# How the Vector and GpSimd engines separate a semaphore wait from the instruction that follows it, in the attention and layer-norm hand-offs

A Trainium2 kernel in raw Bass, reviewed for correctness before it was run.

## The reference

~~~python
import numpy as np
import jax
import jax.numpy as jnp
def _softmax(x, axis=-1):
    return jax.nn.softmax(x, axis=axis)
def _gelu(x):
    return jax.nn.gelu(x, approximate=True)
def _silu(x):
    return jax.nn.silu(x)
def _sigmoid(x):
    return jax.nn.sigmoid(x)
def _layernorm(x, axis=-1, eps=1e-05):
    m = jnp.mean(x, axis=axis, keepdims=True)
    v = jnp.var(x, axis=axis, keepdims=True)
    return (x - m) / jnp.sqrt(v + eps)
def _scatter_add(tgt, idx, src, axis=0):
    return tgt.at[idx].add(src)
def _segment_sum(src, seg, n):
    return jax.ops.segment_sum(src, seg, n)
kernel_name = 'mk_xattn_seq_d2_seqx_r4_aa091e'
def setup_inputs(seed: int=0):
    np.random.seed(seed)
    _w = jnp.asarray
    def _rec_inputs():
        import jax
        import jax.numpy as jnp
        _rk = jax.random.key(seed)
        x = -0.0005207 + 1.001 * jax.random.normal(jax.random.fold_in(_rk, 1), (16, 256, 256), jnp.float32)
        _lenS = 256 - jax.random.randint(jax.random.fold_in(_rk, 7), (16,), 0, max(1, 256 // 4) + 1, jnp.int32)
        _lenS2 = 256 - jax.random.randint(jax.random.fold_in(_rk, 8), (16,), 0, max(1, 256 // 4) + 1, jnp.int32)
        _ctx_1024P = jax.random.normal(jax.random.fold_in(_rk, 11), (16, 16, 256), jnp.float32)
        _ctx_1024c = jax.random.dirichlet(jax.random.fold_in(_rk, 511), 0.3 * jnp.ones((16,), jnp.float32), (16, 256))
        _ctx_1024t = jnp.einsum('bsk,bkd->bsd', _ctx_1024c, _ctx_1024P)
        _ctx_1024t = _ctx_1024t * jax.lax.rsqrt(jnp.mean(jnp.square(_ctx_1024t)) + 1e-12) * 0.953939
        ctx_1024 = -0.000514642 + 1.00011 * (_ctx_1024t + 0.3 * jax.random.normal(jax.random.fold_in(_rk, 611), (16, 256, 256), jnp.float32))
        fside_Bx16xSxS2_0 = -1.47943e-05 + 1.00017 * jax.random.normal(jax.random.fold_in(_rk, 12), (16, 16, 256, 256), jnp.float32)
        return (x, ctx_1024, fside_Bx16xSxS2_0)
    x, ctx_1024, fside_Bx16xSxS2_0 = _rec_inputs()
    def _L0_xattn_setup():
        import jax, jax.numpy as jnp
        import numpy as np
        N_HEADS = 16
        D_MODEL = 256
        D_K = 64
        D_V = 64
        LN_EPS = 1e-06
        key = jax.random.key(seed)
        ks = jax.random.split(key, 16)
        B, L, D = (4, 128, D_MODEL)
        s = 1.0 / np.sqrt(D)
        return {'q': jax.random.normal(ks[0], (B, L, D), jnp.float32), 'k': jax.random.normal(ks[1], (B, L, D), jnp.float32), 'v': jax.random.normal(ks[2], (B, L, D), jnp.float32), 'bias': jax.random.normal(ks[3], (B, N_HEADS, L, L), jnp.float32), 'graph_attn_bias': jax.random.normal(ks[4], (B, N_HEADS, L, L), jnp.float32), 'wq': jax.random.normal(ks[5], (D, N_HEADS * D_K), jnp.float32) * s, 'bq': jnp.zeros((N_HEADS * D_K,), jnp.float32), 'wk': jax.random.normal(ks[6], (D, N_HEADS * D_K), jnp.float32) * s, 'bk': jnp.zeros((N_HEADS * D_K,), jnp.float32), 'wv': jax.random.normal(ks[7], (D, N_HEADS * D_V), jnp.float32) * s, 'bv': jnp.zeros((N_HEADS * D_V,), jnp.float32), 'wo': jax.random.normal(ks[8], (N_HEADS * D_V, D), jnp.float32) * s, 'bo': jnp.zeros((D,), jnp.float32), 'ln_g': jnp.ones((D,), jnp.float32), 'ln_b': jnp.zeros((D,), jnp.float32)}
    _L0_xattn_all = _L0_xattn_setup()
    _L0_xattn_in = {k: v for k, v in _L0_xattn_all.items() if k in ('wq', 'bq', 'wk', 'bk', 'wv', 'bv', 'wo', 'bo', 'ln_g', 'ln_b')}
    del _L0_xattn_all
    def _L1_xattn_setup():
        import jax, jax.numpy as jnp
        import numpy as np
        EPS = 1e-05
        def _layernorm(x, g, b):
            m = jnp.mean(x, axis=-1, keepdims=True)
            v = jnp.mean((x - m) ** 2, axis=-1, keepdims=True)
            return (x - m) / jnp.sqrt(v + EPS) * g + b
        def _mha(x, kv, Wq, Wk, Wv, mask, causal):
            m = mask[:, None]
            Q = jnp.einsum('bsd,hdk->bhsk', x, Wq) * m
            K = jnp.einsum('bsd,hdk->bhsk', kv, Wk) * m
            V = jnp.einsum('bsd,hdk->bhsk', kv, Wv) * m
            energy = jnp.einsum('bhsk,bhtk->bhst', Q, K)
            S = energy.shape[-1]
            lengths = jnp.sum(energy[:, :, 0, :] != 0, axis=-1)
            cols = jnp.arange(S)
            energy = jnp.where(cols[None, None, None, :] >= lengths[:, :, None, None], -jnp.inf, energy)
            if causal:
                energy = jnp.where(cols[None, :] > cols[:, None], -jnp.inf, energy)
            dk = Wq.shape[-1]
            score = jax.nn.softmax(energy / jnp.sqrt(jnp.asarray(dk, energy.dtype)), axis=-1)
            out = jnp.einsum('bhst,bhtk->bhsk', score, V) * m
            B, H, Sx, dkk = out.shape
            return out.transpose(0, 2, 1, 3).reshape(B, Sx, H * dkk)
        key = jax.random.key(seed)
        ks = jax.random.split(key, 20)
        B, S, D, H = (2, 512, 256, 16)
        dk = D // H
        sd = 0.02
        inp = {'x': jax.random.normal(ks[0], (B, S, D), jnp.float32), 'context': jax.random.normal(ks[1], (B, S, D), jnp.float32), 'Wq1': jax.random.normal(ks[2], (H, D, dk), jnp.float32) * sd, 'Wk1': jax.random.normal(ks[3], (H, D, dk), jnp.float32) * sd, 'Wv1': jax.random.normal(ks[4], (H, D, dk), jnp.float32) * sd, 'Wq2': jax.random.normal(ks[5], (H, D, dk), jnp.float32) * sd, 'Wk2': jax.random.normal(ks[6], (H, D, dk), jnp.float32) * sd, 'Wv2': jax.random.normal(ks[7], (H, D, dk), jnp.float32) * sd, 'ln1_g': jnp.ones((D,), jnp.float32), 'ln1_b': jnp.zeros((D,), jnp.float32), 'ln2_g': jnp.ones((D,), jnp.float32), 'ln2_b': jnp.zeros((D,), jnp.float32), 'ln3_g': jnp.ones((D,), jnp.float32), 'ln3_b': jnp.zeros((D,), jnp.float32), 'fc1_w': jax.random.normal(ks[8], (D, D), jnp.float32) * sd, 'fc1_b': jnp.zeros((D,), jnp.float32), 'fc2_w': jax.random.normal(ks[9], (D, D), jnp.float32) * sd, 'fc2_b': jnp.zeros((D,), jnp.float32)}
        return inp
    _L1_xattn_all = _L1_xattn_setup()
    _L1_xattn_in = {k: v for k, v in _L1_xattn_all.items() if k in ('Wq1', 'Wk1', 'Wv1', 'Wq2', 'Wk2', 'Wv2', 'ln1_g', 'ln1_b', 'ln2_g', 'ln2_b', 'ln3_g', 'ln3_b', 'fc1_w', 'fc1_b', 'fc2_w', 'fc2_b')}
    del _L1_xattn_all
    return {'x': x, 'ctx_1024': ctx_1024, 'fside_Bx16xSxS2_0': fside_Bx16xSxS2_0, 'L0_xattn_wq': _L0_xattn_in['wq'], 'L0_xattn_bq': _L0_xattn_in['bq'], 'L0_xattn_wk': _L0_xattn_in['wk'], 'L0_xattn_bk': _L0_xattn_in['bk'], 'L0_xattn_wv': _L0_xattn_in['wv'], 'L0_xattn_bv': _L0_xattn_in['bv'], 'L0_xattn_wo': _L0_xattn_in['wo'], 'L0_xattn_bo': _L0_xattn_in['bo'], 'L0_xattn_ln_g': _L0_xattn_in['ln_g'], 'L0_xattn_ln_b': _L0_xattn_in['ln_b'], 'L1_xattn_Wq1': _L1_xattn_in['Wq1'], 'L1_xattn_Wk1': _L1_xattn_in['Wk1'], 'L1_xattn_Wv1': _L1_xattn_in['Wv1'], 'L1_xattn_Wq2': _L1_xattn_in['Wq2'], 'L1_xattn_Wk2': _L1_xattn_in['Wk2'], 'L1_xattn_Wv2': _L1_xattn_in['Wv2'], 'L1_xattn_ln1_g': _L1_xattn_in['ln1_g'], 'L1_xattn_ln1_b': _L1_xattn_in['ln1_b'], 'L1_xattn_ln2_g': _L1_xattn_in['ln2_g'], 'L1_xattn_ln2_b': _L1_xattn_in['ln2_b'], 'L1_xattn_ln3_g': _L1_xattn_in['ln3_g'], 'L1_xattn_ln3_b': _L1_xattn_in['ln3_b'], 'L1_xattn_fc1_w': _L1_xattn_in['fc1_w'], 'L1_xattn_fc1_b': _L1_xattn_in['fc1_b'], 'L1_xattn_fc2_w': _L1_xattn_in['fc2_w'], 'L1_xattn_fc2_b': _L1_xattn_in['fc2_b']}
def reference(x, ctx_1024, fside_Bx16xSxS2_0, L0_xattn_wq, L0_xattn_bq, L0_xattn_wk, L0_xattn_bk, L0_xattn_wv, L0_xattn_bv, L0_xattn_wo, L0_xattn_bo, L0_xattn_ln_g, L0_xattn_ln_b, L1_xattn_Wq1, L1_xattn_Wk1, L1_xattn_Wv1, L1_xattn_Wq2, L1_xattn_Wk2, L1_xattn_Wv2, L1_xattn_ln1_g, L1_xattn_ln1_b, L1_xattn_ln2_g, L1_xattn_ln2_b, L1_xattn_ln3_g, L1_xattn_ln3_b, L1_xattn_fc1_w, L1_xattn_fc1_b, L1_xattn_fc2_w, L1_xattn_fc2_b):
    import jax
    import jax.numpy as jnp
    def _L0_xattn_ref(q, k, v, bias, graph_attn_bias, wq, bq, wk, bk, wv, bv, wo, bo, ln_g, ln_b):
        import jax, jax.numpy as jnp
        import numpy as np
        N_HEADS = 16
        D_MODEL = 256
        D_K = 64
        D_V = 64
        LN_EPS = 1e-06
        B, Lq, D = q.shape
        H, dk, dv = (N_HEADS, D_K, D_V)
        residual = q
        qh = (q @ wq + bq).reshape(B, Lq, H, dk).transpose(0, 2, 1, 3)
        kh = (k @ wk + bk).reshape(B, k.shape[1], H, dk).transpose(0, 2, 1, 3)
        vh = (v @ wv + bv).reshape(B, v.shape[1], H, dv).transpose(0, 2, 1, 3)
        scores = jnp.einsum('bhqd,bhkd->bhqk', qh / np.sqrt(dk).astype(qh.dtype), kh)
        scores = scores + bias + graph_attn_bias
        weights = jax.nn.softmax(scores, axis=-1)
        ctx = jnp.einsum('bhqk,bhkd->bhqd', weights, vh)
        ctx = ctx.transpose(0, 2, 1, 3).reshape(B, Lq, H * dv)
        out = ctx @ wo + bo + residual
        mu = jnp.mean(out, axis=-1, keepdims=True)
        var = jnp.var(out, axis=-1, keepdims=True)
        out = (out - mu) * jax.lax.rsqrt(var + LN_EPS) * ln_g + ln_b
        return out
    def _L1_xattn_ref(x, context, Wq1, Wk1, Wv1, Wq2, Wk2, Wv2, ln1_g, ln1_b, ln2_g, ln2_b, ln3_g, ln3_b, fc1_w, fc1_b, fc2_w, fc2_b):
        import jax, jax.numpy as jnp
        import numpy as np
        EPS = 1e-05
        def _layernorm(x, g, b):
            m = jnp.mean(x, axis=-1, keepdims=True)
            v = jnp.mean((x - m) ** 2, axis=-1, keepdims=True)
            return (x - m) / jnp.sqrt(v + EPS) * g + b
        def _mha(x, kv, Wq, Wk, Wv, mask, causal):
            m = mask[:, None]
            Q = jnp.einsum('bsd,hdk->bhsk', x, Wq) * m
            K = jnp.einsum('bsd,hdk->bhsk', kv, Wk) * m
            V = jnp.einsum('bsd,hdk->bhsk', kv, Wv) * m
            energy = jnp.einsum('bhsk,bhtk->bhst', Q, K)
            S = energy.shape[-1]
            lengths = jnp.sum(energy[:, :, 0, :] != 0, axis=-1)
            cols = jnp.arange(S)
            energy = jnp.where(cols[None, None, None, :] >= lengths[:, :, None, None], -jnp.inf, energy)
            if causal:
                energy = jnp.where(cols[None, :] > cols[:, None], -jnp.inf, energy)
            dk = Wq.shape[-1]
            score = jax.nn.softmax(energy / jnp.sqrt(jnp.asarray(dk, energy.dtype)), axis=-1)
            out = jnp.einsum('bhst,bhtk->bhsk', score, V) * m
            B, H, Sx, dkk = out.shape
            return out.transpose(0, 2, 1, 3).reshape(B, Sx, H * dkk)
        mask0 = 1.0 - jnp.all(x == 0, axis=2, keepdims=True).astype(x.dtype)
        z = _mha(x, x, Wq1, Wk1, Wv1, mask0, causal=True)
        x1 = _layernorm(x + z, ln1_g, ln1_b)
        mask1 = 1.0 - jnp.all(x1 == 0, axis=2, keepdims=True).astype(x1.dtype)
        z = _mha(x1, context, Wq2, Wk2, Wv2, mask1, causal=False)
        x2 = _layernorm(x1 + z, ln2_g, ln2_b)
        z = jnp.maximum(x2 @ fc1_w.T + fc1_b, 0.0) * mask0
        z = (z @ fc2_w.T + fc2_b) * mask0
        return _layernorm(x2 + z, ln3_g, ln3_b)
    x = _L0_xattn_ref(x, ctx_1024, ctx_1024, fside_Bx16xSxS2_0, fside_Bx16xSxS2_0, L0_xattn_wq, L0_xattn_bq, L0_xattn_wk, L0_xattn_bk, L0_xattn_wv, L0_xattn_bv, L0_xattn_wo, L0_xattn_bo, L0_xattn_ln_g, L0_xattn_ln_b)
    x = _L1_xattn_ref(x, ctx_1024, L1_xattn_Wq1, L1_xattn_Wk1, L1_xattn_Wv1, L1_xattn_Wq2, L1_xattn_Wk2, L1_xattn_Wv2, L1_xattn_ln1_g, L1_xattn_ln1_b, L1_xattn_ln2_g, L1_xattn_ln2_b, L1_xattn_ln3_g, L1_xattn_ln3_b, L1_xattn_fc1_w, L1_xattn_fc1_b, L1_xattn_fc2_w, L1_xattn_fc2_b)
    return x
_drawn_inputs = setup_inputs
def setup_inputs(seed=0):
    import zlib
    import numpy as np
    out = dict(_drawn_inputs(seed))
    spreads = {'L0_xattn_bq': (0.0, 0.1),
     'L0_xattn_bk': (0.0, 0.8),
     'L0_xattn_bv': (0.0, 0.1),
     'L0_xattn_bo': (0.0, 0.1),
     'L0_xattn_ln_g': (1.0, 0.2),
     'L0_xattn_ln_b': (0.0, 0.1),
     'L1_xattn_ln1_g': (1.0, 0.2),
     'L1_xattn_ln1_b': (0.0, 0.1),
     'L1_xattn_ln2_g': (1.0, 0.2),
     'L1_xattn_ln2_b': (0.0, 0.1),
     'L1_xattn_ln3_g': (1.0, 0.2),
     'L1_xattn_ln3_b': (0.0, 0.1),
     'L1_xattn_fc1_b': (0.0, 0.356),
     'L1_xattn_fc2_b': (0.0, 0.1)}
    factors = {'L1_xattn_Wq1': 8.0, 'L1_xattn_Wk1': 8.0, 'L1_xattn_Wq2': 8.0, 'L1_xattn_Wk2': 8.0}
    for name, (base, spread) in spreads.items():
        noise = np.random.default_rng([zlib.crc32(name.encode()), seed]).standard_normal(out[name].shape)
        drawn = base * np.exp(spread * noise) if base else spread * noise
        out[name] = jnp.asarray(drawn.astype(out[name].dtype))
    for name, factor in factors.items():
        out[name] = (out[name] * factor).astype(out[name].dtype)
    return out
~~~

## The kernel before

This version passed the check below.

Parts that the change does not touch are left out, as marked.

~~~python
from contextlib import ExitStack
import numpy as np
import concourse.bass as bass
from concourse import mybir
P = 128
F32 = mybir.dt.float32
F32R = mybir.dt.float32r
BF16 = mybir.dt.bfloat16
I32 = mybir.dt.int32
ALU = mybir.AluOpType
ACT = mybir.ActivationFunctionType
AX = mybir.AxisListType
BIG = 1.0e30
LN_EPS0 = 1e-6
LN_EPS1 = 1e-5
DVE_STEPS = 82
WORK = (["xT", "cT"] + [f"q{n}" for n in range(4)] + [f"k{n}" for n in range(4)] + [f"v{n}" for n in range(4)]
        + [f"pv{n}" for n in range(8)] + [f"ct{n}" for n in range(4)]
        + [f"a.{n}" for n in ("T", "q", "k", "e0", "len", "v", "mT", "pv0", "pv1", "z0", "z1")]
        + [f"b.{n}" for n in ("T", "cT", "q", "k", "e0", "len", "v", "mT", "pv0", "pv1", "z0", "z1")]
        + [f"f.{n}" for n in ("T", "h", "o")])
WORK_PER_BANK = len(WORK) // 2
assert len(WORK) == 2 * WORK_PER_BANK
def build(nc, x, ctx_in, fside, w0, vec0, w1, vec1, out):
    B, S, D = x.shape
    H = fside.shape[1]
    DK0 = 64
    DK1 = D // H
    C = D // P
    NP = H // 2
    E0 = H * DK0
    DV = DK0 + 1
    SPLIT = 3 * DK1
    assert S == 2 * P and C == 2 and H == 16 and DK1 == 16
    stack = ExitStack()
    with stack:
        def sb(name, shape, dt=F32):
            return stack.enter_context(nc.sbuf_tensor(name, shape, dt))
        def sem(name):
            return stack.enter_context(nc.semaphore(name))
        W0 = {n: [sb(f"w0{n}_{p}", [P, C, E0], F32R) for p in ("hi", "lo")] for n in "qkv"}
        Wo = [sb(f"w0o_{p}", [P, E0 // P, D], F32R) for p in ("hi", "lo")]
        W1 = {n: [sb(f"w1{n}_{p}", [P, C, D], F32R) for p in ("hi", "lo")] for n in w1}
        bv_col = sb("bv_col", [P, E0 // P])
        bv_parts = [sb(f"bv_{p}", [P, E0 // P], F32R) for p in ("hi", "lo")]
        rows = sb("rows", [P, len(vec1), D])
        row = {n: rows[:, k, :] for k, n in enumerate(vec1)}
        bq_col = sb("bq_col", [P, NP])
        bk_col = sb("bk_col", [P, NP])
        fb_col = sb("fb_col", [P, C])
        ident = sb("ident", [P, P])
        identb = sb("identb", [P, P], BF16)
        ones = sb("ones", [P, P])
        mask_q = sb("mask_q", [P, 2 * P], BF16)
        mask_k = sb("mask_k", [P, 2 * P], BF16)
        blk = sb("blk", [P, P])
        sel = sb("sel", [P, P // DK1])
        key_row = sb("key_row", [P, S])
        key_col = sb("key_col", [P, 2])
        neg_half = sb("neg_half", [P, 2])
        x_nat = sb("x_nat", [P, 2, D])
        c_nat = sb("c_nat", [P, 2, D])
        T1 = [sb(f"T1_{p}", [P, C, S], F32R) for p in ("hi", "lo")]
        T2 = [sb(f"T2_{p}", [P, C, S], F32R) for p in ("hi", "lo")]
        QZ0 = sb("QZ0", [P, 2, NP, S])
        KT0 = sb("KT0", [P, NP, S])
        V0 = sb("V0", [P, 2, H, DV])
        NR = 4
        ring = sb("ring", [P, NR, 2, 2, S])
        low = sb("low", [P, NR, 2, 2])
        PT = sb("PT", [P, 2, 2, 2, S])
        stage = sb("stage", [P, 2048])
        ctx_cat = stage[:, :].rearrange("p (h e) -> p h e", h=2)
        parts = stage[:, :].rearrange("p (w s g t) -> p w s g t", w=2, s=2, g=2)
        z_raw = stage[:, 0:4 * S].rearrange("p (u t) -> p u t", u=4)
        rec0 = sb("rec0", [P, 2, 2])
        cur = sb("cur", [P, 2, D])
        tmp = sb("tmp", [P, 2, D])
        K1 = x_nat[:, :, :]
        QS1 = sb("QS1", [P, NP, S], F32R)
        KS1 = sb("KS1", [P, NP, S], F32R)
        V1 = V0[:, :, :, 0:32]
        q0c = sb("q0c", [P, 2])
        k0c = sb("k0c", [P, 2])
        junk = tmp[:, 0, :]
        Q0blk = tmp[:, 1, :].rearrange("p (g c) -> p g c", g=2)
        drop = tmp[:, :, :].bitcast(I32)
        max_row = tmp[0:H, 0, :].bitcast(F32R)
        length = sb("length", [P, 2])
        sel_len = sb("sel_len", [P, H])
        keep = sb("keep", [P, 2, H])
        neg_max = sb("neg_max", [P, 2, H])
        mask0 = sb("mask0", [P, 2])
        mask1 = sb("mask1", [P, 2])
        rec1 = sb("rec1", [P, H])
        st = sb("st", [P, 2, 6])
        mv = sb("mv", [P, 2, 2])
        veps = sb("veps", [P, 2])
        rstd = sb("rstd", [P, 2])
        A = [stack.enter_context(nc.psum_tensor(f"A{n}", [P, 512], F32)) for n in range(2)]
        SC = [stack.enter_context(nc.psum_tensor(f"SC{n}", [P, 2, 2, S], F32)) for n in range(2)]
        W = [stack.enter_context(nc.psum_tensor(f"W{n}", [P, 512], F32)) for n in range(2)]
        A_USES = 3 * NP + 1
        weights_in = [sem(f"weights_in{n}") for n in range(2)]
        vectors_in = sem("vectors_in")
        hi_ready = sem("hi_ready")
        bv_step = sem("bv_step")
        bvo_full = sem("bvo_full")
        bo_ready = sem("bo_ready")
        split_ready = sem("split_ready")
        consts_ready = sem("consts_ready")
        pool_step = sem("pool_step")
        x_in = sem("x_in")
        c_in = sem("c_in")
        bias_in = [sem(f"bias_in{n}") for n in range(NR)]
        xb_ready = sem("xb_ready")
        work_full = [sem(f"work_full{n}") for n in range(2)]
        work_free = [sem(f"work_free{n}") for n in range(2)]
        a_full = [sem(f"a_full{n}") for n in range(2)]
        a_free = [sem(f"a_free{n}") for n in range(2)]
        shifted = sem("shifted")
        sc_full = sem("sc_full")
        exp_done = sem("exp_done")
        pv_done = sem("pv_done")
        stats_ready = sem("stats_ready")
        rstd_ready = sem("rstd_ready")
        norm_done = sem("norm_done")
        cm_ready = sem("cm_ready")
        q0_ready = sem("q0_ready")
        q0blk_ready = sem("q0blk_ready")
        len_ready = sem("len_ready")
        sel_ready = sem("sel_ready")
        k1_ready = sem("k1_ready")
        qhi_ready = sem("qhi_ready")
        khi_ready = sem("khi_ready")
        k_parts = sem("k_parts")
        scr_in = sem("scr_in")
        stacks_in = sem("stacks_in")
        v1_ready = sem("v1_ready")
        max_out = sem("max_out")
        max_in = sem("max_in")
        c_used = sem("c_used")
        ring_free = sem("ring_free")
        out_stored = sem("out_stored")
        dve_step = sem("dve_step")
        scratch = nc.dram_tensor("scratch", [2, 2, 2, P, S], F32).ap()
        max_scratch = nc.dram_tensor("max_scratch", [H, S], F32).ap()
        SCALE0 = 0.5 / float(DK0) ** 0.5
        SCALE1 = 1.0 / float(DK1) ** 0.5
        PV_DONES = NP - 2
        def work(name):
            n = WORK.index(name)
            return n % 2, n // 2
        def wait_work_free(eng, i, name):
            b, k = work(name)
            eng.wait_ge(work_free[b], i * WORK_PER_BANK + k)
            return W[b]
        def wait_work_full(eng, i, name):
            b, k = work(name)
            eng.wait_ge(work_full[b], i * WORK_PER_BANK + k + 1)
            return W[b]
        def wait_read(eng, i, name):
            b, k = work(name)
            eng.wait_ge(work_free[b], i * WORK_PER_BANK + k + 1)
        def part_wait(eng):
            eng.wait_ge(bo_ready, 1)
        def filled(ins, name):
            return ins.then_inc(work_full[work(name)[0]], 1)
        def freed(ins, name):
            return ins.then_inc(work_free[work(name)[0]], 1)
        bv_wide = [T[:, 0:4, :].rearrange("p j (e c) -> p (j e) c", e=2) for T in (QS1, KS1)]
        weight_list = ([(w0[n], W0[n]) for n in "qkv"] + [(w0["o"], Wo)] + [(w1[n], W1[n]) for n in w1])
        ring_flat = ring[:, :, :, :, :].rearrange("p n a b s -> p (n a b s)")
        STG = 2048
        def staging(n):
            cols = weight_list[n][0].shape[0] // P * weight_list[n][0].shape[1]
            return ring_flat[:, (n % 2) * STG:(n % 2) * STG + cols], cols
        block = stack.enter_context(nc.Block())
        @block.sync
        def _(sp):
            for n, (dram, _) in enumerate(weight_list):
                if n >= 2:
                    sp.wait_ge(split_ready, n - 1)
                dst, cols = staging(n)
                sp.dma_start(dst.rearrange("p (c n) -> p c n", n=dram.shape[1]),
                             dram.rearrange("(c p) n -> p c n", p=P)).then_inc(weights_in[n % 2], 16)
                if n == 0:
                    nvec = 0
                    for dst_v, src_v in [(bv_col[:, :], vec0["bv"].rearrange("(j r) -> r j", r=P)),
                                         (bq_col[:, :], vec0["bq"].rearrange("(j r) -> r j", r=P)),
                                         (bk_col[:, :], vec0["bk"].rearrange("(j r) -> r j", r=P)),
                                         (fb_col[:, :], vec0["fb"].rearrange("(j r) -> r j", r=P))] + [
                                             (row[m], vec1[m].partition_broadcast(P)) for m in vec1]:
                        sp.dma_start(dst_v, src_v, allow_slow_non_contiguous=True).then_inc(vectors_in, 16)
                        nvec += 1
            sp.wait_ge(split_ready, len(weight_list))
            with sp.Fori(0, B) as i:
                sp.wait_ge(v1_ready, 2 * i)
                sp.dma_start(x_nat[:, :, :], x[i].rearrange("(h p) d -> p h d", p=P)).then_inc(x_in, 16)
                sp.wait_ge(c_used, i)
                sp.dma_start(c_nat[:, :, :], ctx_in[i].rearrange("(h p) d -> p h d", p=P)).then_inc(c_in, 16)
                for p in range(NP):
                    if p < NR:
                        sp.wait_ge(ring_free, NP * i)
                    else:
                        sp.wait_ge(ring_free, NP * i + p - NR + 1)
                    sp.dma_start(ring[:, p % NR], fside[i, 2 * p:2 * p + 2].rearrange("a (h q) k -> q a h k", q=P))\
                        .then_inc(bias_in[p % NR], 16)
            sp.wait_ge(out_stored, 16 * B)
        @block.gpsimd
        def _(pool):
            g = nc.gpsimd
            n = [0]
            def step(ins):
                n[0] += 1
                ins.then_inc(pool_step, 1)
                pool.wait_ge(pool_step, n[0])
            step(g.memset(ones[:, :], 1.0))
            step(g.memset(ident[:, :], 0.0))
            step(g.affine_select(out=ident[:, :], in_=ident[:, :], compare_op=ALU.not_equal, fill=1.0,
                                 base=0, pattern=[[-1, P]], channel_multiplier=1))
            step(g.tensor_copy(identb[:, :], ident[:, :]))
            step(g.memset(mask_q[:, :], -BIG))
            step(g.memset(mask_k[:, :], -BIG))
            step(g.affine_select(out=mask_q[:, 0:P], in_=mask_q[:, 0:P], compare_op=ALU.is_gt, fill=0.0,
                                 base=0, pattern=[[1, P]], channel_multiplier=-1))
            step(g.affine_select(out=mask_k[:, P:2 * P], in_=mask_k[:, P:2 * P], compare_op=ALU.is_gt, fill=0.0,
                                 base=0, pattern=[[-1, P]], channel_multiplier=1))
            for t, inner in ((blk, [[0, DK1]]), (sel, [])):
                v = t[:, :].rearrange("p (j d) -> p j d", d=DK1) if inner else t[:, :]
                step(g.memset(t[:, :], 1.0 if inner else 1.0 / DK1))
                step(g.affine_select(out=v, in_=v, compare_op=ALU.is_ge, fill=0.0, base=0,
                                     pattern=[[-DK1, P // DK1]] + inner, channel_multiplier=1))
                step(g.affine_select(out=v, in_=v, compare_op=ALU.is_ge, fill=0.0, base=DK1 - 1,
                                     pattern=[[DK1, P // DK1]] + inner, channel_multiplier=-1))
            step(g.iota(drop[:, 0], [[1, S]], base=0, channel_multiplier=0))
            step(g.tensor_copy(key_row[:, :], drop[:, 0]))
            step(g.iota(drop[:, 0, 0:2], [[P, 2]], base=0, channel_multiplier=1))
            step(g.tensor_copy(key_col[:, :], drop[:, 0, 0:2]))
            step(g.memset(neg_half[:, :], -0.5))
            step(g.memset(QZ0[:, :, :, :], 0.0))
            step(g.memset(V0[:, :, :, DK0:DV], 1.0))
            pool.wait_ge(vectors_in, 16 * (4 + len(vec1)))
            g.tensor_scalar(bq_col[:, :], bq_col[:, :], SCALE0, 1.0, ALU.mult, ALU.mult).then_inc(consts_ready, 1)
            pool.wait_ge(bo_ready, 1)
            step(g.memset(KS1[:, :, :].bitcast(F32), 1.0))
            with pool.Fori(0, B) as i:
                wait_work_full(pool, i, "xT")
                for h in range(2):
                    ins = g.tensor_tensor(x_nat[:, h], x_nat[:, h], row["bo"], ALU.add)
                ins.then_inc(xb_ready, 1)
                for h in range(H):
                    pool.wait_ge(a_free[h % 2], A_USES * i + h // 2 + 1)
                    part_wait(pool)
                    for qh in range(2):
                        s = ring[:, (h // 2) % NR, h % 2, qh]
                        ins = g.tensor_scalar(s, s, -1.0, low[:, (h // 2) % NR, h % 2, qh:qh + 1], ALU.mult, ALU.add)
                    ins.then_inc(shifted, 1)
                def power(k, eps):
                    pool.wait_ge(stats_ready, 4 * i + k + 1)
                    part_wait(pool)
                    g.tensor_scalar(veps[:, :], mv[:, :, 1], eps, 1.0, ALU.add, ALU.mult).then_inc(pool_step, 1)
                    pool.wait_ge(pool_step, n[0] + 4 * i + k + 1)
                    g.tensor_tensor(rstd[:, :], veps[:, :], neg_half[:, :], ALU.pow).then_inc(rstd_ready, 1)
                def decoder(m):
                    pool.wait_ge(q0_ready, 2 * i + m + 1)
                    part_wait(pool)
                    for gr in range(2):
                        ins = g.tensor_scalar(Q0blk[:, gr], blk[:, :], q0c[:, gr:gr + 1], 1.0, ALU.mult, ALU.mult)
                    ins.then_inc(q0blk_ready, 1)
                power(0, LN_EPS0)
                decoder(0)
                power(1, LN_EPS1)
                decoder(1)
                power(2, LN_EPS1)
                power(3, LN_EPS1)
        @block.scalar
        def _(act):
            s = nc.scalar
            for n, (_, (hi, lo)) in enumerate(weight_list):
                act.wait_ge(weights_in[n % 2], 16 * (n // 2 + 1))
                src, cols = staging(n)
                s.activation(hi[:, :, :].rearrange("p c n -> p (c n)"), src, ACT.Copy).then_inc(hi_ready, 1)
            act.wait_ge(consts_ready, 1)
            with act.Fori(0, B) as i:
                for u in range(4):
                    w = wait_work_full(act, i, f"k{u}")
                    for v in range(2):
                        ins = s.activation(KT0[:, 2 * u + v], w[:, v * S:(v + 1) * S], ACT.Identity,
                                           bias=bk_col[:, 2 * u + v:2 * u + v + 1])
                    freed(ins, f"k{u}")
                for u in range(4):
                    w = wait_work_full(act, i, f"v{u}")
                    freed(s.activation(V0[:, u // 2, 8 * (u % 2):8 * (u % 2) + 8, 0:DK0],
                                       w[:, :].rearrange("p (h d) -> p h d", d=DK0), ACT.Copy), f"v{u}")
                def exps(layer, scale):
                    for p in range(NP):
                        act.wait_ge(sc_full, 3 * NP * i + NP * layer + p + 1)
                        if p >= 2 and layer == 0:
                            wait_work_full(act, i, f"pv{p - 2}")
                        elif p >= 2 and (p - 2) % 4 == 3:
                            wait_work_full(act, i, f"{'ab'[layer - 1]}.pv{(p - 2) // 4}")
                        elif p >= 2:
                            act.wait_ge(pv_done, PV_DONES * (2 * i + layer - 1) + p - 1 - (p - 1) // 4)
                        s.activation(PT[:, p % 2], SC[p % 2][:, :, :, :], ACT.Exp, scale=scale).then_inc(exp_done, 1)
                exps(0, 2.0)
                def decoder(m):
                    t = "ab"[m]
                    w = wait_work_full(act, i, f"{t}.q")
                    s.activation(parts[:, 0, 0].bitcast(F32R), w[:, :].rearrange("p (g t) -> p g t", g=2), ACT.Copy)\
                        .then_inc(qhi_ready, 1)
                    w = wait_work_full(act, i, f"{t}.k")
                    freed(s.activation(K1, w[:, :].rearrange("p (g t) -> p g t", g=2), ACT.Copy), f"{t}.k")
                    wait_read(act, i, f"{t}.q")
                    act.dma_start(scratch[0].rearrange("s g p t -> p s g t"), parts[:, 0]).then_inc(scr_in, 16)
                    act.wait_ge(k1_ready, 2 * i + m + 1)
                    s.activation(parts[:, 1, 0].bitcast(F32R), K1, ACT.Copy).then_inc(khi_ready, 1)
                    act.wait_ge(scr_in, 32 * (2 * i + m) + 16)
                    for gr in range(2):
                        for c, part in enumerate((0, 1, 0)):
                            act.dma_start(QS1[64 * gr + DK1 * c:64 * gr + DK1 * (c + 1)].bitcast(F32),
                                          scratch[0, part, gr].rearrange("(j d) t -> d j t", d=DK1))\
                                .then_inc(stacks_in, 16)
                    for r in range(2):
                        act.dma_start(QS1[64 * r + SPLIT:64 * r + SPLIT + 1].bitcast(F32),
                                      QZ0[DK0:DK0 + 1, 0]).then_inc(stacks_in, 16)
                    act.wait_ge(k_parts, 2 * i + m + 1)
                    act.dma_start(scratch[1].rearrange("s g p t -> p s g t"), parts[:, 1]).then_inc(scr_in, 16)
                    act.wait_ge(scr_in, 32 * (2 * i + m) + 32)
                    for gr in range(2):
                        for c, part in enumerate((0, 0, 1)):
                            act.dma_start(KS1[64 * gr + DK1 * c:64 * gr + DK1 * (c + 1)].bitcast(F32),
                                          scratch[1, part, gr].rearrange("(j d) t -> d j t", d=DK1))\
                                .then_inc(stacks_in, 16)
                    wait_read(act, i, f"{t}.mT")
                    act.dma_start(max_scratch, max_row.bitcast(F32)).then_inc(max_out, 16)
                    act.wait_ge(max_out, 16 * (2 * i + m + 1))
                    for gr in range(2):
                        act.dma_start(QS1[64 * gr + SPLIT:64 * gr + SPLIT + 1].bitcast(F32),
                                      max_scratch[NP * gr:NP * (gr + 1), :].unsqueeze(0)).then_inc(max_in, 16)
                    exps(1 + m, SCALE1)
                    for u in range(2):
                        w = wait_work_full(act, i, f"{t}.pv{u}")
                        freed(s.activation(z_raw[:, 2 * u:2 * u + 2], w[:, :].rearrange("p (v t) -> p v t", v=2),
                                                           ACT.Copy), f"{t}.pv{u}")
                decoder(0)
                decoder(1)
                act.wait_ge(norm_done, 4 * i + 4)
                act.dma_start(out[i].rearrange("(h p) d -> p h d", p=P), tmp[:, :, :]).then_inc(out_stored, 16)
        @block.vector
        def _(dve):
            v = nc.vector
            for n, (_, (hi, lo)) in enumerate(weight_list):
                src, cols = staging(n)
                dve.wait_ge(hi_ready, n + 1)
                v.tensor_tensor(lo[:, :, :].rearrange("p c n -> p (c n)"), src,
                                hi[:, :, :].rearrange("p c n -> p (c n)").bitcast(F32), ALU.subtract)\
                    .then_inc(split_ready, 1)
            dve.wait_ge(consts_ready, 1)
            v.tensor_copy(bv_parts[0][:, :], bv_col[:, :]).then_inc(bv_step, 1)
            dve.wait_ge(bv_step, 1)
            v.tensor_tensor(bv_parts[1][:, :], bv_col[:, :], bv_parts[0][:, :].bitcast(F32), ALU.subtract)\
                .then_inc(bv_step, 1)
            dve.wait_ge(bv_step, 2)
            for k in range(2):
                for j in range(E0 // P):
# ... lines 367 to 369 left out
            dve.wait_ge(bvo_full, 1)
            v.tensor_tensor(row["bo"], row["bo"], A[0][:, 0:D], ALU.add).then_inc(bo_ready, 1)
            STEPS = DVE_STEPS
            with dve.Fori(0, B) as i:
# ... lines 374 to 382 left out
                def layer_norm(src, k, gain, bias):
# ... lines 384 to 387 left out
                    for h in range(2):
                        ins = v.bn_aggr(mv[:, h], st[:, h])
                        if h == 0:
                            ins.then_inc(dve_step, 1)
                            done[0] += 1
                        else:
                            ins.then_inc(stats_ready, 1)
                    dve.wait_ge(dve_step, STEPS * i + done[0])
# ... lines 396 to 399 left out
                    for h in range(2):
                        step(v.tensor_tensor(src[:, h], src[:, h], row[gain], ALU.mult))
                    dst = tmp if k == 3 else cur
                    if k == 3:
                        dve.wait_ge(out_stored, 16 * i)
                    for h in range(2):
                        ins = v.tensor_tensor(dst[:, h], src[:, h], row[bias], ALU.add)
                        if h == 0:
                            ins.then_inc(dve_step, 1)
                            done[0] += 1
                        else:
                            ins.then_inc(norm_done, 1)
                    dve.wait_ge(dve_step, STEPS * i + done[0])
# ... lines 413 to 415 left out
                for u in range(4):
                    w = wait_work_full(dve, i, f"q{u}")[:, :].rearrange("p (v t) -> p v t", v=2)
                    for a in range(2):
                        r = slice(64 * a, 64 * a + 64)
                        ins = v.scalar_tensor_tensor(
                            QZ0[r, a, 2 * u:2 * u + 2], w[r], SCALE0,
                            bq_col[r, 2 * u:2 * u + 2].unsqueeze(2).broadcast_to([64, 2, S]), ALU.mult, ALU.add)
                    freed(ins, f"q{u}")
                def score(p):
                    slot = p % NR
                    dve.wait_ge(bias_in[slot], 16 * (NP // NR) * i + 16 * (p // NR) + 16)
                    for a in range(2):
                        dve.wait_ge(a_full[a], A_USES * i + p + 1)
                        part_wait(dve)
                        for qh in range(2):
                            s = ring[:, slot, a, qh]
                            ins = v.tensor_tensor_reduce(out=s, in0=A[a][:, qh * S:(qh + 1) * S], in1=s, scale=-1.0,
                                                         scalar=3.0e38, op0=ALU.add, op1=ALU.min,
                                                         accum_out=low[:, slot, a, qh:qh + 1])
                        ins.then_inc(a_free[a], 1)
# ... lines 436 to 451 left out
                for h in range(2):
                    dve.wait_ge(a_full[h], A_USES * i + NP + 1)
                    ins = v.tensor_tensor(cur[:, h], A[h][:, 0:D], x_nat[:, h], ALU.add).then_inc(a_free[h], 1)
                    dve.wait_ge(a_free[h], A_USES * i + NP + 1)
                layer_norm(cur, 0, "ln_g", "ln_b")
# ... lines 457 to 460 left out
                def decoder(m):
# ... lines 462 to 477 left out
                    for gr in range(2):
                        ins = v.tensor_scalar(junk, w[:, gr * S:(gr + 1) * S], 0.0, None, ALU.not_equal,
                                              ALU.add, accum_out=length[:, gr:gr + 1])
                        if gr == 0:
                            step(ins)
# ... lines 483 to 517 left out
                    for h in range(2):
# ... lines 519 to 526 left out
                        wait_read(dve, i, f"{t}.z{h}")
                        step(v.tensor_tensor(cur[:, h], cur[:, h], tmp[:, h], ALU.add))
                    layer_norm(cur, 1 + m, ("ln1_g", "ln2_g")[m], ("ln1_b", "ln2_b")[m])
                dve.wait_ge(out_stored, 16 * i)
# ... lines 531 to 534 left out
                for c in range(C):
                    step(v.tensor_scalar(tmp[:, c], w[:, c], fb_col[:, c:c + 1], 0.0, ALU.add, ALU.max))
                step(v.tensor_copy(T2[0][:, :, :], tmp[:, :, :]))
                freed(v.tensor_tensor(T2[1][:, :, :], tmp[:, :, :], T2[0][:, :, :].bitcast(F32), ALU.subtract), "f.h")
                w = wait_work_full(dve, i, "f.o")[:, :].rearrange("p (h d) -> p h d", h=2)
                for h in range(2):
                    ins = v.tensor_tensor(tmp[:, h], w[:, h], row["fc2_b"], ALU.add)
                    if h == 0:
                        step(ins)
                freed(ins, "f.o")
                wait_read(dve, i, "f.o")
                for h in range(2):
                    step(v.scalar_tensor_tensor(cur[:, h], tmp[:, h], mask0[:, h:h + 1], cur[:, h], ALU.mult, ALU.add))
                layer_norm(cur, 3, "ln3_g", "ln3_b")
                assert done[0] == DVE_STEPS, done[0]
        @block.tensor
        def _(pe):
# ... lines 552 to 565 left out
            ins.then_inc(bvo_full, 1)
            pe.wait_ge(bo_ready, 1)
            with pe.Fori(0, B) as i:
                def transpose4(name, src):
# ... lines 570 to 614 left out
                def turn(p):
                    if p >= 2:
                        pe.wait_ge(exp_done, 3 * NP * i + p - 1)
                    else:
                        pe.wait_ge(exp_done, 3 * NP * i)
                    for a in range(2):
# ... lines 621 to 653 left out
                def project(u):
                    wait_split(f"ct{u}")
                    T = (T1, T2)[u % 2]
# ... lines 657 to 672 left out
                def decoder(m):
# ... lines 674 to 730 left out
                    def turn(p):
                        if p >= 2:
                            pe.wait_ge(exp_done, 3 * NP * i + NP * (1 + m) + p - 1)
                        else:
                            pe.wait_ge(exp_done, 3 * NP * i + NP * (1 + m))
                        for gr in range(2):
# ... lines 737 to 744 left out
                    def weigh(p):
# ... lines 746 to 751 left out
                        for gr in range(2):
                            r = 32 * (2 * (p % 2) + gr)
                            for kh in range(2):
                                lo = P if causal and kh == 1 else 0
                                ins = t.matmul(w[r:r + 32, (u % 2) * S + lo:(u % 2 + 1) * S],
                                               V1[:, kh, NP * gr + p, :], PT[:, p % 2, gr, kh, lo:S],
                                               start=kh == 0, stop=kh == 1, tile_position=(0, r))
                        if p % 4 == 3:
                            filled(ins, name)
                        else:
                            ins.then_inc(pv_done, 1)
                    pe.wait_ge(max_in, 32 * (2 * i + m + 1))
# ... lines 764 to 794 left out
def kernel(x, ctx_1024, fside_Bx16xSxS2_0, **v):
# ... lines 796 to 799 left out
    D = x.shape[-1]
# ... lines 801 to 818 left out
    dram = {n: nc.dram_tensor("in_" + n, a.shape, mybir.dt.from_np(a.dtype), kind="ExternalInput").ap()
# ... lines 820 to 822 left out
    out = nc.dram_tensor("out", x.shape, F32, kind="ExternalOutput").ap()
# ... lines 824 to 827 left out
~~~

## The change

The helper `part_wait` stands between a real semaphore wait and the instruction that needs it, among other places in the score loop, the shift loop, the layer-norm power step and the decoder's block query. It used to do this with a second wait that is always met. It now issues a tiny instruction into a two-column `carrier` tile, a memset on Vector or a one-column add on GpSimd. That instruction takes the wait, and the real one follows it in the engine's queue.

~~~diff
--- before.py
+++ after.py
@@ -96,8 +96,9 @@
         st = sb("st", [P, 2, 6])
         mv = sb("mv", [P, 2, 2])
         veps = sb("veps", [P, 2])
         rstd = sb("rstd", [P, 2])
+        carrier = sb("carrier", [P, 2])
         A = [stack.enter_context(nc.psum_tensor(f"A{n}", [P, 512], F32)) for n in range(2)]
         SC = [stack.enter_context(nc.psum_tensor(f"SC{n}", [P, 2, 2, S], F32)) for n in range(2)]
         W = [stack.enter_context(nc.psum_tensor(f"W{n}", [P, 512], F32)) for n in range(2)]
         A_USES = 3 * NP + 1
@@ -162,9 +163,12 @@
         def wait_read(eng, i, name):
             b, k = work(name)
             eng.wait_ge(work_free[b], i * WORK_PER_BANK + k + 1)
         def part_wait(eng):
-            eng.wait_ge(bo_ready, 1)
+            if eng.engine == nc.vector.engine:
+                nc.vector.memset(carrier[:, 0:1], 0.0)
+            else:
+                nc.gpsimd.tensor_tensor(carrier[:, 1:2], neg_half[:, 0:1], neg_half[:, 0:1], ALU.add)
         def filled(ins, name):
             return ins.then_inc(work_full[work(name)[0]], 1)
         def freed(ins, name):
             return ins.then_inc(work_free[work(name)[0]], 1)
~~~

## The check

The check is the build for the chip, then a run in the instruction-level simulator with its race detector on. The run must end, and the outputs must be finite and agree with the reference within bounds. The ways it can end:

A. it passes
B. a data race: two accesses to the same memory (SBUF, PSUM or DRAM) that nothing orders, a PSUM bank conflict among them
C. a semaphore race: a wait that different increments can meet, or an increment or clear that is not ordered with a wait and can change what the wait sees
D. deadlock or hang: instructions wait on each other for ever, whether the build finds the cycle, the simulator stops, or the run times out
E. NaN or inf turns up in an output or on the way
F. wrong values: finite, but they differ from the reference by more than the check allows
G. a read of memory that was never written or still holds another tile's data, or an access out of bounds
H. the build refuses the kernel: no space, an operand or instruction that the hardware rules do not allow, or a check of the builder such as low-precision accumulation
I. the chip stops the program with an error

## The review, before the run

**What the old line ordered.** `eng.wait_ge(bo_ready, 1)` orders nothing new inside the loops. GpSimd has already passed `pool.wait_ge(bo_ready, 1)` before its loop. Vector made the increment itself, and PE holds at `pe.wait_ge(bo_ready, 1)` before it feeds `a_full` in the loop. `bo_ready` only ever reaches 1, so removing these waits drops no edge.

**Real waits.** Each one is still issued ahead of the new instruction.
- In `score`, `dve.wait_ge(a_full[a], A_USES * i + p + 1)` precedes the memset, and the `tensor_tensor_reduce` pair follows it.
- On GpSimd, the waits on `a_free`, `stats_ready` and `q0_ready` precede the add.
- Whether a wait stands alone or is carried by the small instruction, the queue is in order, so the consumer cannot start earlier.

**Counts.** The new instructions have no `then_inc`.
- Vector issues 16 memsets per trip in `score`, 8 pairs by 2 heads.
- GpSimd issues 16 + 4 + 2 = 22 adds per trip.
- `DVE_STEPS` stays 82, and `pool_step` still rises by four per trip through `power`, matching `n[0] + 4 * i + k + 1`.
- `a_free`, `shifted`, `rstd_ready` and `q0blk_ready` are untouched. No semaphore race or hang follows.

**Carrier, across engines.** Vector writes column 0 and GpSimd writes column 1, which are separate 4-byte words. The accepted kernel already relies on such fine separation: Vector writes `low[:, slot, 1, :]` while GpSimd may be reading `low[:, slot, 0, :]`.

**Carrier, within one engine (least trusted).** Successive memsets overwrite the same word, and no semaphore passes between them.
- The memset for `a=1` waits on `a_full[1]`. Nothing visible makes that depend on the completion for `a=0`.
- The GpSimd adds do the same in column 1.
- This is write-after-write in one in-order queue, and nobody ever reads the tile.
- The accepted code relies on in-order completion: two reductions write `ring` and `low`, only the last increments `a_free`, and GpSimd reads both halves.
- PE also writes one PSUM region twice with no wait, in `start=kh == 0, stop=kh == 1`.
- The Trainium skill's VectorE page (DVE Perf Modes) documents a same-engine read-after-write hazard. It names none for overwrites.
- The `step(ins)` between the two writes of `junk` could mean that overwrites are checked. However, the `f.o` loop has the same step with no overlap, so it looks like habit.
- No visible line on Vector or GpSimd closes this point, so a strict checker could report it.

**Uninitialised reads.** `carrier` is never read. `neg_half` is written once with a stepped memset before the GpSimd loop, and is only read afterwards.

**Operands.** The memset is fp32 `[128, 1]` in SBUF. The add has two fp32 `[128, 1]` inputs, both starting at partition 0, which is close to the existing `rstd` `tensor_tensor`. GpSimd touches no PSUM.

**Engine choice.** `eng.engine == nc.vector.engine` needs the block's argument to expose `engine`. That argument already serves `wait_ge` and `Fori` as an engine object. Only `dve` and `pool` call the helper in the visible code.

**Space.** Counting with 32-byte rounding, and taking eight `w1` matrices and ten `vec1` rows (their lists are not shown), the old tiles come to about 211,904 bytes per partition. `carrier` brings that to about 211,936. The Trainium skill's SBUF page gives roughly 208 KiB usable, or 212,992 bytes. It fits with about 1 KiB left.

**Numerics.** No value that reaches `out` changes. The cost is extra engine time, including one more GpSimd SBUF read per hand-off.

Chances: A 57%, B 29%, C 2%, D 2%, E 1%, F 2%, G 1%, H 5%, I 1%.

Forecast: A

## The result

The version failed with a data race.

~~~text
RaceCondition: Single-core race (core 0)
WRITE(carrier) without proper synchronization with prior op WRITE(carrier) which is DVE instruction #44, but this WRITE is only synchronized with DVE instructions through #43.
Prior Instruction I-790 : DVE Memset wait:S[a_full0]>=R[DVE_tmp_787] out=[dt.float32@carrier_set:[[2, 128], [1, 1]]] mode=Const constant=0 
Current Instruction I-794 : DVE Memset wait:S[a_full1]>=R[DVE_tmp_787] out=[dt.float32@carrier_set:[[2, 128], [1, 1]]] mode=Const constant=0 
~~~

## The repair

A later version passed the same check. Against the failing version:

~~~diff
--- before.py
+++ after.py
@@ -91,19 +91,19 @@
         keep = sb("keep", [P, 2, H])
         neg_max = sb("neg_max", [P, 2, H])
         mask0 = sb("mask0", [P, 2])
         mask1 = sb("mask1", [P, 2])
         rec1 = sb("rec1", [P, H])
         st = sb("st", [P, 2, 6])
         mv = sb("mv", [P, 2, 2])
         veps = sb("veps", [P, 2])
         rstd = sb("rstd", [P, 2])
-        carrier = sb("carrier", [P, 2])
+        carrier = sb("carrier", [P, 64])
         A = [stack.enter_context(nc.psum_tensor(f"A{n}", [P, 512], F32)) for n in range(2)]
         SC = [stack.enter_context(nc.psum_tensor(f"SC{n}", [P, 2, 2, S], F32)) for n in range(2)]
         W = [stack.enter_context(nc.psum_tensor(f"W{n}", [P, 512], F32)) for n in range(2)]
         A_USES = 3 * NP + 1
         weights_in = [sem(f"weights_in{n}") for n in range(2)]
         vectors_in = sem("vectors_in")
         hi_ready = sem("hi_ready")
         bv_step = sem("bv_step")
         bvo_full = sem("bvo_full")
@@ -157,23 +157,26 @@
             eng.wait_ge(work_free[b], i * WORK_PER_BANK + k)
             return W[b]
         def wait_work_full(eng, i, name):
             b, k = work(name)
             eng.wait_ge(work_full[b], i * WORK_PER_BANK + k + 1)
             return W[b]
         def wait_read(eng, i, name):
             b, k = work(name)
             eng.wait_ge(work_free[b], i * WORK_PER_BANK + k + 1)
+        carriers = []
         def part_wait(eng):
+            column = carrier[:, len(carriers):len(carriers) + 1]
+            carriers.append(column)
             if eng.engine == nc.vector.engine:
-                nc.vector.memset(carrier[:, 0:1], 0.0)
+                nc.vector.memset(column, 0.0)
             else:
-                nc.gpsimd.tensor_tensor(carrier[:, 1:2], neg_half[:, 0:1], neg_half[:, 0:1], ALU.add)
+                nc.gpsimd.tensor_tensor(column, neg_half[:, 0:1], neg_half[:, 0:1], ALU.add)
         def filled(ins, name):
             return ins.then_inc(work_full[work(name)[0]], 1)
         def freed(ins, name):
             return ins.then_inc(work_free[work(name)[0]], 1)
         bv_wide = [T[:, 0:4, :].rearrange("p j (e c) -> p (j e) c", e=2) for T in (QS1, KS1)]
         weight_list = ([(w0[n], W0[n]) for n in "qkv"] + [(w0["o"], Wo)] + [(w1[n], W1[n]) for n in w1])
         ring_flat = ring[:, :, :, :, :].rearrange("p n a b s -> p (n a b s)")
         STG = 2048
         def staging(n):
~~~

## Which parts matter

Each of these was run through the same check:

- only the part of the repair at lines 100 to 100 (from `carrier = sb("carrier", [P, 2])`) of the failing version: failed with a data race, as before
- only the part of the repair at lines 166 to 170 (from `def part_wait(eng):`) of the failing version: was refused by the build ("IndexError: slice (Some(2), Some(3), None) for dimension 1 is out of range [0, 2] for [128, 2] /   line 831, in kernel: build(nc, dram["x"], dram["ctx"], dram["fside"], group("w0"), group("vec0"), group("w1"), group("vec1"), out) /   line 217, in build: @block.gpsimd")

## Why

**The fault.** Every Vector call of `part_wait` issues `nc.vector.memset(carrier[:, 0:1], 0.0)`. In `score` the helper runs once for each `a`, so two memsets write the same column of the same tile. Nothing between them makes the second wait for the first to complete.

**The order of events.** In one call of `score(p)` Vector issues these in turn:
- the memset for `a=0`, held by `a_full[0]`;
- two `tensor_tensor_reduce`, the second of which increments `a_free[0]`;
- the memset for `a=1`, held by `a_full[1]`.

The message shows this pair. I-790 waits on `a_full0`, I-794 waits on `a_full1`, and both compare with the register `DVE_tmp_787`. That fits the expression `A_USES * i + p + 1`, which is the same for both heads of one `p`. Both outputs are `[[2, 128], [1, 1]]`, which is one column of a two-column tile.

The first memset has no `then_inc`. The first signal issued after it that can vouch for it is the `a_free[0]` increment on the second reduction. Vector does not wait on that increment before the second memset. That memset's only wait is for PE's increment of `a_full[1]`, and the tool finds nothing behind that wait which covers I-790. Hence I-790 is instruction #44, and the second write is "only synchronized with DVE instructions through #43". Being issued later on the same engine does not count as ordering here.

The helper before the change wrote no memory, so it had nothing to race on.

**What the repair does.** The lines `column = carrier[:, len(carriers):len(carriers) + 1]` and `carriers.append(column)` give each call made at build time its own column. The two memsets no longer overlap. The wider tile, `[P, 64]`, makes room for the columns.

The partial runs separate the two. The wider tile alone failed with the race as before, since every memset still wrote column 0. The new helper alone was refused at the third column of a two-column tile. So the separate columns remove the race, and the width only lets them be built.

The visible GpSimd calls number 16 + 4 + 2 = 22. If `score` is called once per pair, Vector adds 16 there, which makes 38 of 64 for the calls shown.

**Cure or silence.** It is a cure, because no two of these instructions share a word within a trip. A column is written again only in the next trip. By then Vector has waited on `dve_step` in the last `layer_norm`, and GpSimd has waited on `pool_step` in `power(3, LN_EPS1)`. Each of these waits is for an instruction issued after that trip's carrier writes on its engine.

**Not settled.** The message does not say which `p` or trip it is, nor what instruction #43 is. GpSimd's adds into column 1 have the same form, but the report names only Vector. Whether they would be reported too was not run.

## On a chip

Nothing shown points to harm on a chip. By the code, both memsets write 0.0 to a column that no instruction reads, so either order leaves the same bytes and reaches no output. The Trainium skill's VectorE page (DVE Perf Modes) measures a same-engine read-after-write hazard and gives no measurement for overwrites, so only the checker is shown to object.

## The review in hindsight

The review found the right place, called it least trusted, gave B 29%, and still forecast A. The step that went wrong begins with "This is write-after-write in one in-order queue, and nobody ever reads the tile." It leaned towards the view that issue order satisfies the checker and that an unread tile is exempt.

Its precedents did not fit. The two reductions write different halves of `ring` and `low`, and GpSimd reads them after a semaphore. They show that a later completion covers an earlier one for whoever waits on it. They do not show that an overwrite with no wait is accepted. The PE pair is accumulation on another engine.

The closest precedent in the code was set aside with "so it looks like habit." Both passes write `junk` in full, and `if gr == 0: step(ins)` stands exactly between them. Vector's `step` is among the lines left out, but GpSimd's adds a signal and a wait. The similar step in the `f.o` loop, where nothing overlaps, shows that a step alone proves nothing, but it does not show that the one at `junk` is spare; no run removed it.

The review also wrote "No visible line on Vector or GpSimd closes this point". A suspicion left open like that on a run with the race detector on should have turned the forecast to B. Its checks of counts, space and the engine test were sound.

## What to carry to other kernels

When an instruction is added on Vector or GpSimd only to carry a wait, treat its output as a real buffer: list every write to it and find the semaphore wait or explicit drain between each overlapping pair. In this run the checker did not take issue order on Vector as that wait, even though the values were equal and never read. A scratch word for each call made at build time (one call site in an unrolled loop makes many) removes the overlap within a trip; check also that the tile is wide enough for all of them and that some wait covers each word before the next loop trip writes it. When looking for a precedent in accepted code, match the pattern exactly: disjoint writes followed by a signal say nothing about overlapping writes without one.
